# A change to a kernel

A Trainium2 kernel in raw Bass. Each change is traced through the code before it is run; then its result is given, and at the end why.

## The inputs

From the reference program:

~~~python
kernel_name = 'mk_flamingo_gated_d2_seqx_r2_5f6f96'
~~~

The reference program's inputs, by name, type and shape:

~~~text
x: float32 [8, 512, 512]
ctx_1024: float32 [8, 512, 512]
g_xattn: float32 [2]
g_ffn: float32 [2]
L0_xattn_Wq: float32 [512, 512]
L0_xattn_bq: float32 [512]
L0_xattn_Wk: float32 [512, 512]
L0_xattn_bk: float32 [512]
L0_xattn_Wv: float32 [512, 512]
L0_xattn_bv: float32 [512]
L0_xattn_Wo: float32 [512, 512]
L0_xattn_bo: float32 [512]
L0_ffn_w_gate: float32 [1536, 512]
L0_ffn_w_up: float32 [1536, 512]
L0_ffn_w_down: float32 [512, 1536]
L1_xattn_Wq: float32 [512, 512]
L1_xattn_bq: float32 [512]
L1_xattn_Wk: float32 [512, 512]
L1_xattn_bk: float32 [512]
L1_xattn_Wv: float32 [512, 512]
L1_xattn_bv: float32 [512]
L1_xattn_Wo: float32 [512, 512]
L1_xattn_bo: float32 [512]
L1_ffn_router_w: float32 [512, 8]
L1_ffn_router_b: float32 [8]
L1_ffn_w1: float32 [8, 512, 1024]
L1_ffn_b1: float32 [8, 1024]
L1_ffn_w2: float32 [8, 1024, 512]
L1_ffn_b2: float32 [8, 512]
~~~

## The kernel

This version passes the check below. Parts that the changes do not touch are left out, as marked.

~~~python
from contextlib import ExitStack
import numpy as np
import concourse.bass as bass
from concourse import mybir
F32 = mybir.dt.float32
F32R = mybir.dt.float32r
BF16 = mybir.dt.bfloat16
I16 = mybir.dt.int16
U16 = mybir.dt.uint16
I32 = mybir.dt.int32
U32 = mybir.dt.uint32
ALU = mybir.AluOpType
ACT = mybir.ActivationFunctionType
AX = mybir.AxisListType
P = 128
B, S, D = 8, 512, 512
T = B * S
NT = T // P
DT = D // P
ST = S // P
H, HD = 16, 32
HG = P // HD
G = H // HG
# ... lines 24 to 33 left out
    def sem(name):
        made.append(nc.alloc_semaphore(tag + name))
        return made[-1]
    return sem
def f32(ap):
# ... lines 39 to 44 stand in the diff
    keys_of = [(max(0, q - span), q + 1) if masked else (0, ST) for q in range(ST)]
    queries_of = [(k, min(ST, k + span + 1)) if masked else (0, ST) for k in range(ST)]
    NY = B * G
    PW = (span + 1) * P if masked else S
    with ExitStack() as ctx:
        def sb(name, shape, dt=F32):
            return ctx.enter_context(nc.sbuf_tensor(tag + name, shape, dt))
        def ps(name, shape, dt=F32):
            return ctx.enter_context(nc.psum_tensor(tag + name, shape, dt))
        sem = stage_semaphores(nc, ctx, tag)
        w_hi = sb("w_hi", [P, 3, DT, D], F32R)
        w_lo = sb("w_lo", [P, 3, DT, D], F32R)
        wo = sb("wo", [P, DT, D])
        bo_row = sb("bo_row", [P, D])
        ctx_raw = sb("ctx_raw", [P, DT, S])
        ctx_hi = sb("ctx_hi", [P, DT, S], F32R)
        ctx_lo = sb("ctx_lo", [P, DT, S], F32R)
        x_tile = sb("x_tile", [P, ST, D])
        ht_hi = sb("ht_hi", [P, DT, S], F32R)
        ht_lo = sb("ht_lo", [P, DT, S], F32R)
        qk_hi = sb("qk_hi", [P, 2, 2, S], F32R)
        qk_lo = sb("qk_lo", [P, 2, 2, S], F32R)
        NR = 3 * HD + 1
        q_stack = sb("q_stack", [P, 2, HG, S], F32R)
        k_stack = sb("k_stack", [P, 2, HG, S], F32R)
        v_sb = sb("v_sb", [P, ST, D])
        probs = sb("probs", [P, 2, HG, PW])
        negmax = sb("negmax", [P, HG, ST])
        negmax_t = sb("negmax_t", [HG * ST, P], F32R)
        sums = sb("sums", [P, S])
# ... lines 75 to 98 stand in the diff
            mask_row = sb("mask_row", [P, PW], BF16)
            cos_t = sb("cos_t", [P, S])
            sin_t = sb("sin_t", [P, S])
            swap = sb("swap", [P, 2, S])
# ... lines 103 to 107 left out
        psm = ps("psm", [P, 512])
# ... lines 109 to 143 left out
        s_nm_p = sem("s_nm_p")
        s_nm_t = sem("s_nm_t")
        s_st = sem("s_st")
# ... lines 147 to 152 stand in the diff
        s_o = sem("s_o")
        s_o_out = sem("s_o_out")
        s_res = [sem("s_res0"), sem("s_res1")]
# ... lines 156 to 158 left out
        s_ve_o = sem("s_ve_o")
        s_rstd_o = sem("s_rstd_o")
        s_nmr_o = sem("s_nmr_o")
# ... lines 162 to 168 stand in the diff
        MU = 2 if masked else 1
        STACK = 16 * 2 * 3 * HG
        NCONST = 16 * (7 + 3 * masked)
        M_STEPS = [range(0, 3), range(3, 6), range(6, 8), range(0)]
# ... lines 173 to 179 stand in the diff
        def fillers(b, g, k):
            y, ahead, behind = b * G + g, b + 1 < B, b > 0
            if k == 0:
                return [("qk", 2 * (y + 2) + Q), ("qk", 2 * (y + 2) + K)] if y + 2 < NY else []
            if (g, k) == (0, 1):
                return [("v", b * ST + 3)]
            if g == 1 and k in (1, 2):
                return [("t", (b + 1) * ST + 2 * k - 2), ("t", (b + 1) * ST + 2 * k - 1)] if ahead else []
            if (g, k) in O_STEPS:
                return [("o", (b - 1) * ST + O_STEPS.index((g, k)))] if behind else []
            if g == 3 and k:
                return [("v", (b + 1) * ST + k - 1)] if ahead else []
            return []
        order = [("t", t) for t in range(ST)] + [("qk", n) for n in range(4)] + [("v", t) for t in range(3)]
        for y in range(NY):
            for k in range(ST):
                order += fillers(y // G, y % G, k)
# ... lines 197 to 205 left out
        def _(sp):
            def rows_of(a, o):
                return a[o // ST, o % ST * P:(o % ST + 1) * P, :]
            def to_stack(y):
                for kind, dst, parts in ((Q, q_stack, (qk_hi, qk_hi, qk_lo)), (K, k_stack, (qk_hi, qk_lo, qk_hi))):
                    sp.wait_ge(s_lo, 2 * y + kind + 1)
                    for part, src in enumerate(parts):
                        for j in range(HG):
                            sp.dma_start(f32(dst[HD * part:HD * part + HD, y % 2, j, :]),
                                         f32(src[HD * j:HD * j + HD, y % 2, kind, :])).then_inc(s_stack[y % 2], 16)
            def maximum_rows(y):
                sp.wait_ge(s_nm_t, y + 1)
                row = f32(q_stack[3 * HD:NR, y % 2, :, :]).rearrange("r j (t q) -> r (j t) q", t=ST)
# ... lines 219 to 227 left out
            def load_residual(o):
# ... lines 229 to 232 left out
                    sp.wait_ge(s_bvo, 1)
                sp.dma_start(x_new[:, o % 2, :], rows_of(x_in, o)).then_inc(s_res[o % 2], 16)
            def store(o):
# ... lines 236 to 242 stand in the diff
                if m == 1:
                    load_ctx(0)
            loads = [(ident[:], consts["ident"]), (b_col[Q][:], cols["bq"]), (b_col[K][:], cols["bk"]),
                     (bv_col[:], cols["bv"]), (bo_row[:], bo_in), (gate_col[:], gate), (wo[:], w_in[3])]
            if masked:
# ... lines 248 to 254 left out
            for b in range(B):
                for g in range(G):
                    y, o = b * G + g, (b - 1) * ST
                    if b and g != 1:
                        load_residual(o + g)
                    if y + 1 < NY:
                        if y:
                            sp.wait_ge(s_st, y * ST * HG)
# ... lines 263 to 272 left out
                    if y + 1 < NY:
# ... lines 274 to 276 left out
                load_residual((B - 1) * ST + t)
                if t:
                    store((B - 1) * ST + t - 1)
# ... lines 280 to 286 stand in the diff
                sp.wait_ge(s_last, 17)
        @block.scalar
        def _(act):
            def context(b, d):
                act.wait_ge(s_ctx_in, (b + 1) * 16)
                if b and d == 0:
                    act.wait_ge(s_qk, 2 * b * G)
                    act.wait_ge(s_v, b * ST)
                act.activation(ctx_hi[:, d, :], ctx_raw[:, d, :], ACT.Copy).then_inc(s_ctx_hi, 1)
            def transposed(n):
                t = n % ST
                act.wait_ge(s_t, n + 1)
                act.activation(ht_hi[:, :, t * P:(t + 1) * P], bank("t", n).rearrange("p (d t) -> p d t", d=DT),
                               ACT.Copy).then_inc(s_ht_hi, 1)
            def queries_keys(n):
# ... lines 302 to 306 left out
                act.activation(dst, bank("qk", n), ACT.Identity,
                               bias=b_col[kind][:, y % G:y % G + 1]).then_inc(done, 1)
            def turned(n):
                y, kind = n // 2, n % 2
                act.wait_ge(s_rope, n + 1)
                act.activation(qk_hi[:, y % 2, kind, :], f32(qk_lo[:, y % 2, kind, :]), ACT.Copy).then_inc(s_hi, 1)
            def values(n):
                act.wait_ge(s_v, n + 1)
                if n >= ST:
                    act.wait_ge(s_pv, (n // ST * G - 1) * ST + n % ST + 1)
                act.activation(v_sb[:, n % ST, :], bank("v", n), ACT.Copy).then_inc(s_v_out, 1)
            def exponential(y, k, j):
                q0, q1 = queries_of[k]
# ... lines 320 to 325 stand in the diff
            def take_out(y):
                b, g = y // G, y % G
                act.wait_ge(s_pv, (y + 1) * ST)
                if y:
# ... lines 330 to 345 stand in the diff
                act.activation(w_hi[:, m], raw_of[m], ACT.Copy).then_inc(s_w_hi, 1)
            for d in range(DT):
                context(0, d)
# ... lines 349 to 351 left out
            act.activation(w_hi[:, 2], raw_of[2], ACT.Copy).then_inc(s_w_hi, 1)
            act.wait_ge(s_const, NCONST)
            act.activation(tanh_g[:], gate_col[:], ACT.Tanh).then_inc(s_tanh, 1)
# ... lines 355 to 361 left out
            def evacuate(b, g, k):
                y, n = b * G + g, 2 * (b * G + g + 2)
# ... lines 364 to 401 left out
        def _(pool):
# ... lines 403 to 406 left out
            def deviation(n):
                t = n % ST
                pool.wait_ge(s_ve, n + 1)
                pool.tensor_tensor(rstd[:, t:t + 1], ve[:, t:t + 1], halfneg[:], ALU.pow).then_inc(s_rstd, 1)
            def deviation_out(o):
                i = o % 2
                pool.wait_ge(s_ve_o, o + 1)
                pool.tensor_tensor(rstd_o[:, i:i + 1], ve_o[:, i:i + 1], halfneg[:], ALU.pow).then_inc(s_rstd_o, 1)
# ... lines 415 to 420 left out
            def normalise_heads(y, t):
                cut = slice(t * P, (t + 1) * P)
                slot = att_slot(y // G, y % G)
# ... lines 424 to 429 stand in the diff
            pool.wait_ge(s_setup, 2)
            for t in range(ST):
                deviation(t)
# ... lines 433 to 438 left out
                    turn(n)
            pool.wait_ge(s_bo, 2)
            for b in range(B):
# ... lines 442 to 475 stand in the diff
                add_bias((B - 1) * ST + t)
                deviation_out((B - 1) * ST + t)
        @block.vector
        def _(dve):
            def stats(n):
# ... lines 481 to 487 left out
                dve.tensor_scalar(ve[:, t:t + 1], mv[:, t, 1:2], EPS, None, ALU.add).then_inc(s_ve, 1)
            def normalise(n):
                t = n % ST
                dve.wait_ge(s_rstd, n + 1)
                dve.tensor_scalar(x_tile[:, t, :], x_tile[:, t, :], mv[:, t, 0:1], rstd[:, t:t + 1],
                                  ALU.subtract, ALU.mult).then_inc(s_hn, 1)
            def transposed_low(n):
                t = n % ST
                cut = (slice(None), slice(None), slice(t * P, (t + 1) * P))
# ... lines 497 to 499 left out
            def low(n):
# ... lines 501 to 505 left out
                else:
                    dve.scalar_tensor_tensor(dst, bank("qk", n), b_col[kind][:, y % G:y % G + 1], hi,
                                             ALU.add, ALU.subtract).then_inc(s_lo, 1)
# ... lines 509 to 514 left out
            def turn(n):
# ... lines 516 to 519 left out
                dve.tensor_tensor(lin, lin, swap[:, kind, :], ALU.add).then_inc(s_rope, 1)
            def maximum(y, i):
                q, j = i // 2, i % 2 * 2
                k0, k1 = keys_of[q]
                dve.wait_ge(s_pa, y * NM + i + 1)
                if masked:
                    for u in range(2):
                        tile = pa[:, u, k0 * P:k1 * P]
                        dve.tensor_tensor_reduce(tile, tile, mask_row[:, PW - (k1 - k0) * P:PW], 1.0, -3.0e38,
                                                 ALU.add, ALU.max, negmax[:, j + u, q:q + 1]).then_inc(s_max, 1)
                else:
                    dve.tensor_reduce(negmax[:, j:j + 2, q:q + 1], pa[:], AX.X, ALU.max).then_inc(s_max, 1)
            def maxima_to_rows(y):
                dve.wait_ge(s_nm_p, y + 1)
                if y:
                    dve.wait_ge(s_mrow[(y - 1) % 2], ((y - 1) // 2 + 1) * 16)
                dve.tensor_scalar(negmax_t[:], pa[0:HG * ST, 0, 0:P], -1.0, None, ALU.mult).then_inc(s_nm_t, 1)
# ... lines 537 to 543 stand in the diff
                dve.wait_ge(s_xb, o + 1)
                dve.scalar_tensor_tensor(x_new[:, i, :], bank("o", o), tanh_g[:], x_new[:, i, :],
                                         ALU.mult, ALU.add).then_inc(s_o_out, 1)
                dve.wait_ge(s_o_out, o + 1)
                dve.bn_stats(bn_o[:, i, :], x_new[:, i, :]).then_inc(s_bn_o, 1)
# ... lines 549 to 551 left out
                dve.tensor_scalar(ve_o[:, i:i + 1], mv_o[:, i, 1:2], EPS, None, ALU.add).then_inc(s_ve_o, 1)
            def out_scale(o):
                i = o % 2
                dve.wait_ge(s_rstd_o, o + 1)
                dve.scalar_tensor_tensor(nmr_o[:, i:i + 1], mv_o[:, i, 0:1], -1.0, rstd_o[:, i:i + 1],
                                         ALU.mult, ALU.mult).then_inc(s_nmr_o, 1)
# ... lines 558 to 564 stand in the diff
            for t in range(ST):
                stats(t)
            for t in range(ST):
# ... lines 568 to 570 left out
            dve.memset(f32(k_stack[3 * HD:NR]), 1.0).then_inc(s_setup, 1)
# ... lines 572 to 576 left out
            for g in range(G):
                dve.tensor_scalar(x_new[:, 0, g * P:(g + 1) * P], ident[:], 0.0, bv_col[:, g:g + 1],
                                  ALU.mult, ALU.add).then_inc(s_bv, 1)
            if masked:
# ... lines 581 to 596 left out
            for i in range(NM):
                maximum(0, i)
            maxima_to_rows(0)
            dve.wait_ge(s_bvo, 1)
            dve.tensor_tensor(bo_row[:], bo_row[:], po[:], ALU.add).then_inc(s_bo, 1)
            dve.wait_ge(s_bo, 1)
            dve.wait_ge(s_tanh, 1)
            dve.tensor_scalar(bo_row[:], bo_row[:], tanh_g[:], None, ALU.mult).then_inc(s_bo, 1)
            for b in range(B):
                ahead = b + 1 < B
                for g in range(G):
# ... lines 608 to 620 stand in the diff
                    if b and g:
                        out_stats(o + (0, 0, 1, 3)[g])
                    if g == 1 and ahead:
                        normalise((b + 1) * ST)
                        normalise((b + 1) * ST + 1)
                    if more:
                        maximum(y + 1, 3)
                    if later:
                        swap_halves(n + Q) if rope else low(n + Q)
                    if more:
                        maximum(y + 1, 4)
                    if later:
                        swap_halves(n + K) if rope else low(n + K)
                    if more:
                        maximum(y + 1, 5)
                    if g == 1 and ahead:
                        normalise((b + 1) * ST + 2)
# ... lines 638 to 643 stand in the diff
                    if g == 1 and ahead:
                        transposed_low((b + 1) * ST)
# ... lines 646 to 652 stand in the diff
                        out_max(o + 2)
                    if b >= 2 and g == 0:
                        out_max(o - 1)
# ... lines 656 to 663 stand in the diff
                    if rope and later:
                        turn(n + Q)
                        turn(n + K)
                        low(n + Q)
                        low(n + K)
                    if g == 0 and ahead:
# ... lines 670 to 675 left out
            for t in range(ST):
                invert_sums(NY - 1, t)
            out_max(last - 1)
            for o in range(last, NT):
# ... lines 680 to 684 left out
            if hmax_out is not None:
                dve.wait_ge(s_hmax, NT)
                dve.tensor_reduce(hmax_all[:], hmax[:], AX.X, ALU.max).then_inc(s_last, 1)
        @block.tensor
        def _(pe):
            def open_tile(kind, n):
                before = place[kind, n] - 2
                if before >= 0:
                    pe.wait_ge(*taken(*order[before]))
                return bank(kind, n)
            def three_passes(out, lhs, rhs, between):
                for d in range(DT):
                    (lh, ll), (rh, rl) = lhs(d), rhs(d)
                    for n, (l, r) in enumerate(((lh, rh), (lh, rl), (ll, rh))):
                        mm = pe.matmul(out, l, r, start=(d == 0 and n == 0), stop=(d == DT - 1 and n == 2))
# ... lines 700 to 702 left out
            def project_qk(n, between):
# ... lines 704 to 708 left out
                cut = slice(g * P, (g + 1) * P)
                three_passes(open_tile("qk", n), lambda d: (w_hi[:, kind, d, cut], w_lo[:, kind, d, cut]),
                             lambda d: (hi[:, d, :], lo[:, d, :]), between).then_inc(s_qk, 1)
            def project_v(n, between):
                cut = slice(n % ST * P, (n % ST + 1) * P)
                three_passes(open_tile("v", n), lambda d: (ctx_hi[:, d, cut], ctx_lo[:, d, cut]),
                             lambda d: (w_hi[:, 2, d, :], w_lo[:, 2, d, :]), between).then_inc(s_v, 1)
            def transpose(n, between):
                out = open_tile("t", n)
                pe.wait_ge(s_hn, n + 1)
                for d in range(DT):
                    mm = pe.transpose(out[:, d * P:(d + 1) * P], x_tile[:, n % ST, d * P:(d + 1) * P], ident[:])
                mm.then_inc(s_t, 1)
                between()
            def project_out(n, between):
                b, t = n // ST, n % ST
                out = open_tile("o", n)
                pe.wait_ge(s_norm, (b * G + G - 1) * ST + t + 1)
                for g in range(G):
                    mm = pe.matmul(out, att[:, att_slot(b, g), t * P:(t + 1) * P], wo[:, g, :],
# ... lines 729 to 731 left out
                mm.then_inc(s_o, 1)
            def score_max(y, i):
# ... lines 734 to 741 left out
                for u in range(2):
                    j = i % 2 * 2 + u
                    rows = slice(HD * j, HD * j + HD)
                    mm = pe.matmul(pa[:, u, k0 * P:k1 * P], qk_hi[rows, y % 2, Q, q * P:(q + 1) * P],
                                   qk_hi[rows, y % 2, K, k0 * P:k1 * P], start=True, stop=True)
                mm.then_inc(s_pa, 1)
            def transpose_maxima(y):
                pe.wait_ge(s_max, (y + 1) * NM * MU)
                pe.transpose(pa[0:HG * ST, 0, 0:P], negmax[:].rearrange("p j q -> p (j q)"), ident[:]).then_inc(s_nm_p, 1)
            def score(y, k, j):
# ... lines 752 to 756 left out
                if n >= 2:
                    pe.wait_ge(s_exp, n - 1)
                out = pst[:, n % 2, :]
                mm = pe.matmul(out[:, q0 * P:q1 * P], k_stack[0:NR, y % 2, j, k * P:(k + 1) * P],
                               q_stack[0:NR, y % 2, j, q0 * P:q1 * P], start=True, stop=not masked)
                if masked:
                    far = k + span < ST
                    mm = pe.matmul(out[:, k * P:(k + 1) * P], ident_b[:], masks[:, 1, :], start=False, stop=not far)
                    if far:
                        mm = pe.matmul(out[:, (q1 - 1) * P:q1 * P], ident_b[:], masks[:, 0, :],
                                       start=False, stop=True)
                mm.then_inc(s_st, 1)
            def value_products(y, k, with_ones):
                b, g = y // G, y % G
                q0, q1 = queries_of[k]
# ... lines 772 to 778 stand in the diff
                for j in range(HG):
                    h = g * HG + j
                    lhs = ones[:] if with_ones else v_sb[:, k, h * HD:(h + 1) * HD]
# ... lines 782 to 789 stand in the diff
                if t == 0:
                    pe.wait_ge(s_const, NCONST)
                transpose(t, nothing)
# ... lines 793 to 799 left out
            pe.wait_ge(s_bv, G)
            for g in range(G):
                mm = pe.matmul(po[:], x_new[:, 0, g * P:(g + 1) * P], wo[:, g, :], start=(g == 0), stop=(g == G - 1))
            mm.then_inc(s_bvo, 1)
# ... lines 804 to 808 left out
            for b in range(B):
                for g in range(G):
                    y = b * G + g
                    for k in range(ST):
                        maxima = iter(M_STEPS[k] if y + 1 < NY else ())
# ... lines 814 to 817 left out
                        before = (y, k - 1) if k else (y - 1, ST - 1)
# ... lines 819 to 821 left out
                        if k == 3 and y + 1 < NY:
                            transpose_maxima(y + 1)
                        if before[0] >= 0:
                            value_products(*before, False)
# ... lines 826 to 832 stand in the diff
                                project_qk(n, row_maxima)
                            if kind == "v":
                                project_v(n, row_maxima)
                            if kind == "t":
                                transpose(n, row_maxima)
# ... lines 838 to 845 stand in the diff
IT = I // P
QBLOCK = 32
QMAX_A = 2.0 ** 15 - 1.0
# ... lines 849 to 884 left out
def mlp_weights(nc, weights, ident_in, ident, gate_w, up_w, spill):
    with ExitStack() as ctx:
        def sb(name, shape, dt=F32):
            return ctx.enter_context(nc.sbuf_tensor("mw_" + name, shape, dt))
        sem = stage_semaphores(nc, ctx, "mw_")
# ... lines 890 to 899 left out
        pt = ctx.enter_context(nc.psum_tensor("mw_pt", [P, 2, 512], F32))
# ... lines 901 to 922 left out
        def where(b, m, c):
            if m == 2:
                return down_hi[:, c % 2], down_lo[:, c % 2]
            cut = bass.ds(b * (3 * P) + c * P, P)
            return tuple(w[:, :, cut] for w in (gate_w, up_w)[m])
        @block.sync
        def _(sp):
# ... lines 930 to 943 left out
        def _(dve):
# ... lines 945 to 948 left out
            with dve.Fori(0, RB) as b:
# ... lines 950 to 955 left out
                for n, (m, c) in enumerate(units):
# ... lines 957 to 959 left out
                    dve.tensor_reduce(amax[:, u, :], v, AX.X, ALU.max, apply_absolute_value=True).then_inc(s_amax, 1)
# ... lines 961 to 964 left out
                    dve.reciprocal(rstep[:, u, :], step[:, u, :]).then_inc(s_rstep, 1)
# ... lines 966 to 978 left out
        def _(pe):
            pe.wait_ge(s_ident, 16)
            with pe.Fori(0, RB) as b:
                for n in range(NU):
                    pe.wait_ge(s_wq, b * NU + n + 1)
                    pe.wait_ge(s_lo, b * NU + n + 1)
                    for d in range(DT):
                        mm = pe.transpose(pt[:, n % 2, d * P:(d + 1) * P], wq[:, n % 2, d * P:(d + 1) * P], ident[:])
                    mm.then_inc(s_pt, 1)
        @block.scalar
        def _(act):
            with act.Fori(0, RB) as b:
                for n, (m, c) in enumerate(units):
                    if m == 2:
                        before = b * 2 + c // 2 + 1 if c % 2 == 0 else b + 1
                        act.wait_ge(s_down[c % 2], before * 32)
                    passed(act, s_pt, b * NU + n + 1, s_passed_act)
                    hi, _ = where(b, m, c)
                    act.activation(hi, pt[:, n % 2, :].rearrange("p (d o) -> p d o", d=DT), ACT.Copy).then_inc(s_hi, 1)
def sigmoid_u16(dve, sig, out):
    return dve.tensor_scalar(out, sig, SIG_ONE, SIG_ONE - 1.0, ALU.mult, ALU.min)
def mlp_inner(nc, m, h_in, hmax_in, ident, weights, spill, silu_q, scale, inv, peak, peak_all, mix, find_scale):
    with ExitStack() as ctx:
        def sb(name, shape, dt=F32):
            return ctx.enter_context(nc.sbuf_tensor(f"mi{m}_" + name, shape, dt))
        sem = stage_semaphores(nc, ctx, f"mi{m}_")
# ... lines 1005 to 1021 left out
        pt = ctx.enter_context(nc.psum_tensor(f"mi{m}_pt", [P, 2, 512], F32))
        pm = ctx.enter_context(nc.psum_tensor(f"mi{m}_pm", [P, 4, 512], F32))
# ... lines 1024 to 1074 left out
        def _(sp):
# ... lines 1076 to 1096 left out
        def _(act):
            def widen(b, t):
                act.wait_ge(s_pt, b * ST + t + 1)
                act.wait_ge(s_int, b * ST + t + 3)
                act.activation(h_q[:, t % 2, :], h_int[:, t % 2, :], ACT.Copy).then_inc(s_q, 1)
            def hi(b, v, t):
                act.wait_ge(s_pt, b * ST + t + 3)
                act.activation(ht_hi[:, v, :, t * P:(t + 1) * P], pt[:, t % 2, :].rearrange("p (d t) -> p d t", d=DT),
                               ACT.Copy).then_inc(s_hi, 1)
            def silu_to_int(i):
# ... lines 1107 to 1110 left out
                act.activation(cells(b, n), raw[:, n % 2], ACT.Copy, scale=inv["silu"][:]).then_inc(s_silu_int, 1)
            def body(b, v, more, half):
                for n in range(IT):
# ... lines 1114 to 1118 left out
                    act.activation(out[:, n // 2 % 2, n % 2, :], pm[:, n % 4, :], ACT.Copy).then_inc(s_out, 1)
                    if more and n in WIDEN:
                        widen(b + 1, WIDEN.index(n))
                    if m == 1:
                        i = b * IT + n
                        if half == 0 and n % 2 == 0:
                            passed(act, s_raw[0], (b * (IT // 2) + n // 2 + 1) * 16, s_passed_act)
                            act.activation(cells(b, n), raw[:, 0], ACT.Copy, scale=inv["gate"][:]).then_inc(s_gate_int[0], 1)
# ... lines 1127 to 1147 left out
        def _(pool):
# ... lines 1149 to 1159 left out
        def _(dve):
# ... lines 1161 to 1231 left out
        def _(pe):
            def turn(b, t):
                pe.wait_ge(s_q, b * ST + t + 3)
                pe.wait_ge(s_lo, b * ST + t + 1)
                for d in range(DT):
                    mm = pe.transpose(pt[:, t % 2, d * P:(d + 1) * P], h_q[:, t % 2, d * P:(d + 1) * P], ident[:])
                mm.then_inc(s_pt, 1)
            def body(b, v, more, half):
                pe.wait_ge(s_lo, b * ST + ST + 2)
                for n in range(IT):
                    pe.wait_ge(s_out, b * IT + n + 1)
                    cut = slice(n * P, (n + 1) * P)
                    for d in range(DT):
                        ops = ((w_hi, ht_hi), (w_hi, ht_lo), (w_lo, ht_hi))
                        for p, (w, h) in enumerate(ops):
                            mm = pe.matmul(pm[:, n % 4, :], w[:, d, cut], h[:, v, d, :],
# ... lines 1248 to 1255 left out
def mlp_product(nc, spill, silu_q, scale, inv, peak, peak_all, mix, find_scale):
    with ExitStack() as ctx:
        def sb(name, shape, dt=F32):
            return ctx.enter_context(nc.sbuf_tensor("mp_" + name, shape, dt))
        sem = stage_semaphores(nc, ctx, "mp_")
# ... lines 1261 to 1278 left out
        def _(sp):
# ... lines 1280 to 1285 left out
        def _(act):
# ... lines 1287 to 1295 left out
        def _(dve):
# ... lines 1297 to 1318 left out
        def _(pool):
            pool.wait_ge(s_top, NPAIR + 1)
            pool.partition_all_reduce(peak_all[:, 0:1], peak[:, 0:1], P, bass.bass_isa.ReduceOp.max).then_inc(s_all, 1)
def mlp_down(nc, spill, silu_q, up_w, x_in, x_out, gate, scale, inv):
    with ExitStack() as ctx:
        def sb(name, shape, dt=F32):
            return ctx.enter_context(nc.sbuf_tensor("md_" + name, shape, dt))
        sem = stage_semaphores(nc, ctx, "md_")
# ... lines 1327 to 1335 left out
        x_new = sb("x_new", [P, 2, D])
        gate_col = sb("gate_col", [P, 1])
        tanh_g = sb("tanh_g", [P, 1])
        factor = sb("factor", [P, 1])
        pd = ctx.enter_context(nc.psum_tensor("md_pd", [P, 2, ST, 512], F32))
# ... lines 1341 to 1360 left out
        def _(sp):
# ... lines 1362 to 1391 left out
        def _(act):
# ... lines 1393 to 1402 left out
        def _(dve):
# ... lines 1404 to 1444 left out
        def _(pe):
            pe.wait_ge(s_wd, 32)
            with pe.Fori(0, B // 2) as bb:
                for v in range(2):
                    for c in range(NP):
# ... lines 1450 to 1452 left out
                        for t in range(ST):
                            cut = slice(t * P, (t + 1) * P)
                            for k in range(2):
                                i = 2 * c + k
                                ops = ((p_hi, 0), (p_hi, 1), (p_lo, 0))
                                for p, (lhs, part) in enumerate(ops):
                                    mm = pe.matmul(pd[:, v, t, :], lhs[:, c % 2, k, cut], wd[part][:, i, :],
                                                   start=(i == 0 and p == 0), stop=(i == IT - 1 and p == 2))
                        mm.then_inc(s_used, 1)
E_N = 8
# ... lines 1463 to 1467 left out
CT = 5
# ... lines 1469 to 1482 left out
def route(nc, h_in, router_w, router_b, gate, consts, tokens, token_of, slot_of, weight):
    with ExitStack() as ctx:
        def sb(name, shape, dt=F32):
            return ctx.enter_context(nc.sbuf_tensor("r_" + name, shape, dt))
        def ps(name, shape):
            return ctx.enter_context(nc.psum_tensor("r_" + name, shape, F32))
        sem = stage_semaphores(nc, ctx, "r_")
# ... lines 1490 to 1494 left out
        before = sb("before", [P, P])
        ones = sb("ones", [P, P])
# ... lines 1497 to 1499 left out
        gate_col = sb("gate_col", [P, 1])
        tanh_g = sb("tanh_g", [P, 1])
# ... lines 1502 to 1528 left out
        s_exp = sem("s_exp")
# ... lines 1530 to 1546 left out
        def _(sp):
# ... lines 1548 to 1560 left out
        def _(act):
# ... lines 1562 to 1572 left out
        def _(pe):
            def logits(bb, n):
# ... lines 1575 to 1579 left out
                for d in range(DT):
                    mm = pe.matmul(pl[:, v, t * E_N:(t + 1) * E_N], h_t[:, n % 2, d * P:(d + 1) * P], rw[:, d, :],
# ... lines 1582 to 1584 left out
            with pe.Fori(0, B // 2) as bb:
                for n in range(2 * ST):
# ... lines 1587 to 1590 left out
                    for d in range(DT):
                        mm = pe.transpose(pt[:, n % 2, d * P:(d + 1) * P], h[:, v, t, d * P:(d + 1) * P], ident[:])
# ... lines 1593 to 1603 left out
        def _(dve):
# ... lines 1605 to 1682 left out
        def _(pool):
# ... lines 1684 to 1689 left out
def experts(nc, h_in, w1, w2, b1, b2, ident_in, token_of, expert_out):
    rows = h_in.rearrange("b s d -> (b s) d")
    with ExitStack() as ctx:
        def sb(name, shape, dt=F32):
            return ctx.enter_context(nc.sbuf_tensor("e_" + name, shape, dt))
        sem = stage_semaphores(nc, ctx, "e_")
        HALF = CW // 2
# ... lines 1697 to 1715 left out
        pt = ctx.enter_context(nc.psum_tensor("e_pt", [P, 2, 512], F32))
        ph = ctx.enter_context(nc.psum_tensor("e_ph", [P, 2, 2, 512], F32))
        po = ctx.enter_context(nc.psum_tensor("e_po", [P, 2, 512], F32))
# ... lines 1719 to 1742 left out
        def load(sp, e):
            first = isinstance(e, int)
# ... lines 1745 to 1758 left out
        def _(sp):
# ... lines 1760 to 1772 left out
        def _(pool):
# ... lines 1774 to 1779 left out
            with pool.Fori(0, E_N) as e:
# ... lines 1781 to 1783 left out
                for half in range(2):
                    cut = slice(half * W2CUT, (half + 1) * W2CUT)
# ... lines 1786 to 1789 left out
        def _(act):
# ... lines 1791 to 1797 left out
            with act.Fori(0, E_N) as e:
# ... lines 1799 to 1801 left out
                for c in range(CE):
                    for f in range(FT):
# ... lines 1804 to 1810 left out
                        if c == 0 and f in (1, 3):
                            cut = slice(f // 2 * W2CUT, (f // 2 + 1) * W2CUT)
# ... lines 1813 to 1816 left out
        def _(dve):
            def put_index(n, c):
                dve.tensor_copy(index[:, c, :], token_of[:, bass.ds(n * CT, CT)]).then_inc(s_index, 1)
            def transposed(n, c):
                for s in range(CT):
                    cut = (slice(None), slice(None), slice(s * P, (s + 1) * P))
# ... lines 1823 to 1846 left out
        def _(pe):
            def transpose(n, c, e):
                pe.wait_ge(s_x[c], (e + 1) * (CT * 16))
                for s in range(CT):
                    pe.wait_ge(s_xt, n * CT + s + 1)
                    for d in range(DT):
                        mm = pe.transpose(pt[:, (c * CT + s) % 2, d * P:(d + 1) * P], x[:, c, s, d * P:(d + 1) * P], ident[:])
# ... lines 1854 to 1888 left out
        def sb(name, shape, dt=F32):
            return ctx.enter_context(nc.sbuf_tensor("c_" + name, shape, dt))
        sem = stage_semaphores(nc, ctx, "c_")
# ... lines 1892 to 2038 left out
~~~

## The check

Each version is built for the chip and then run in the instruction-level simulator with its race detector on. The run must end, and the outputs must be finite and agree with the reference within bounds. A version can fail by a data race, a semaphore race, a deadlock, NaN or inf, wrong values, a read of memory that it has not written, or a refusal by the build. The simulator fills memory that was never written with NaN and refuses most reads of bytes that still belong to an earlier tile.

## Change 1, to the kernel above

~~~diff
--- before.py
+++ after.py
@@ -39,6 +39,7 @@
     return ap.bitcast(F32)
 def attention(nc, layer, x_in, x_out, h_out, hmax_out, ctx_t, w_in, cols, bo_in, gate, consts):
     rope = masked = layer == 1
+    presum = not masked
     tag = f"a{layer}_"
     SCALE = float(HD) ** -0.5
     span = WINDOW // P
@@ -75,24 +76,32 @@
         att = sb("att", [P, G + 2, S])
         ones = sb("ones", [P, HD])
         ident = sb("ident", [P, P])
-        b_col = [sb("bq_col", [P, G]), sb("bk_col", [P, G])]
-        bv_col = sb("bv_col", [P, G])
-        gate_col = sb("gate_col", [P, 1])
-        tanh_g = sb("tanh_g", [P, 1])
+        small = sb("small", [P, 6 * ST + 4 * 2 + 4])
+        columns = iter(range(6 * ST + 4 * 2 + 4))
+        def few(n):
+            first = [next(columns) for _ in range(n)][0]
+            return small[:, first:first + n]
+        b_col = [few(G), few(G)]
+        bv_col = few(G)
+        gate_col = few(1)
+        tanh_g = few(1)
         bn = sb("bn", [P, ST, 6])
         mv = sb("mv", [P, ST, 2])
-        ve = sb("ve", [P, ST])
-        rstd = sb("rstd", [P, ST])
-        halfneg = sb("halfneg", [P, 1])
+        ve = few(ST)
+        rstd = few(ST)
+        halfneg = few(1)
         x_new = sb("x_new", [P, 2, D])
-        h_new = sb("h_new", [P, 2, D])
+        NH = 1 if presum else 2
+        h_new = sb("h_new", [P, NH, D])
+        if presum:
+            acc = sb("acc", [P, HG, S])
         bn_o = sb("bn_o", [P, 2, 6])
         mv_o = sb("mv_o", [P, 2, 2])
-        ve_o = sb("ve_o", [P, 2])
-        rstd_o = sb("rstd_o", [P, 2])
-        nmr_o = sb("nmr_o", [P, 2])
+        ve_o = few(2)
+        rstd_o = few(2)
+        nmr_o = few(2)
         hmax = sb("hmax", [P, NT])
-        hmax_all = sb("hmax_all", [P, 1])
+        hmax_all = few(1)
         if masked:
             ident_b = sb("ident_b", [P, P], BF16)
             masks = sb("masks", [P, 2, P], BF16)
@@ -147,6 +156,8 @@
         s_exp = sem("s_exp")
         s_pv = sem("s_pv")
         s_sums = sem("s_sums")
+        s_add_p = sem("s_add_p")
+        s_add_v = sem("s_add_v")
         s_po_out = sem("s_po_out")
         s_recip = sem("s_recip")
         s_norm = sem("s_norm")
@@ -162,7 +173,7 @@
         s_h = sem("s_h")
         s_hmax = sem("s_hmax")
         s_store_x = [sem("s_store_x0"), sem("s_store_x1")]
-        s_store_h = [sem("s_store_h0"), sem("s_store_h1")]
+        s_store_h = [sem(f"s_store_h{i}") for i in range(NH)]
         s_last = sem("s_last")
         block = ctx.enter_context(nc.Block())
         NM = 2 * ST
@@ -173,7 +184,12 @@
         SETUP = 8 if masked else 3
         Q, K = 0, 1
         O_STEPS = [(0, 3), (1, 3), (2, 1), (2, 3)]
-        H_STEPS = [(1, 2), (2, 2), (3, 0)]
+        H_STEPS = [(1, 2), (2, 2), (3, 1)]
+        ADDS_P, ADDS_V = 2 + HG + HG, 2
+        def added(y, k, j):
+            if k < 2:
+                return (s_add_p, y * ADDS_P + j + 1) if j < 2 else (s_add_v, y * ADDS_V + j - 1)
+            return s_add_p, y * ADDS_P + 2 + (k - 2) * HG + j + 1
         SWAP = [(i + HD // 2) % HD for i in range(HD)]
         raw_of = [att[:, 0:DT, :], v_sb[:],
                   probs[:].rearrange("p a j q -> p (a j q)")[:, 0:DT * D].rearrange("p (d q) -> p d q", d=DT)]
@@ -236,7 +252,7 @@
                 sp.wait_ge(s_o_out, o + 1)
                 sp.dma_start(rows_of(x_out, o), x_new[:, o % 2, :]).then_inc(s_store_x[o % 2], 16)
                 sp.wait_ge(s_h, o + 1)
-                sp.dma_start(rows_of(h_out, o), h_new[:, o % 2, :]).then_inc(s_store_h[o % 2], 16)
+                sp.dma_start(rows_of(h_out, o), h_new[:, o % NH, :]).then_inc(s_store_h[o % NH], 16)
             load_x(0)
             for m in range(3):
                 sp.dma_start(raw_of[m], w_in[m]).then_inc(s_w[m], 16)
@@ -280,7 +296,8 @@
             store(NT - 1)
             for i in range(2):
                 sp.wait_ge(s_store_x[i], NT // 2 * 16)
-                sp.wait_ge(s_store_h[i], NT // 2 * 16)
+            for i in range(NH):
+                sp.wait_ge(s_store_h[i], NT // NH * 16)
             if hmax_out is not None:
                 sp.wait_ge(s_last, 1)
                 sp.dma_start(hmax_out, hmax_all[:]).then_inc(s_last, 16)
@@ -320,6 +337,8 @@
                 n = (y * ST + k) * HG + j
                 if j == 0 and y * ST + k >= 2:
                     act.wait_ge(s_pv, y * ST + k - 1)
+                if presum and y * ST + k >= 2:
+                    act.wait_ge(*added(*divmod(y * ST + k - 2, ST), j))
                 act.wait_ge(s_st, n + 1)
                 act.activation(probs[:, k % 2, j, 0:(q1 - q0) * P], pst[:, n % 2, q0 * P:q1 * P],
                                ACT.Exp, scale=SCALE).then_inc(s_exp, 1)
@@ -330,16 +349,17 @@
                     act.wait_ge(s_norm, y * ST)
                 if b and (g >= 2 or b >= 2):
                     act.wait_ge(s_o, (b if g >= 2 else b - 1) * ST)
-                act.activation(sums[:], psm[:], ACT.Copy).then_inc(s_sums, 1)
+                if not presum:
+                    act.activation(sums[:], psm[:], ACT.Copy).then_inc(s_sums, 1)
                 act.activation(att[:, att_slot(b, g), :], po[:], ACT.Copy).then_inc(s_po_out, 1)
             def scaled(o):
                 i = o % 2
                 act.wait_ge(s_nmr_o, o + 1)
-                if o >= 2:
-                    act.wait_ge(s_store_h[i], o // 2 * 16)
+                if o >= NH:
+                    act.wait_ge(s_store_h[o % NH], o // NH * 16)
                     if hmax_out is not None:
-                        act.wait_ge(s_hmax, o - 1)
-                act.activation(h_new[:, i, :], x_new[:, i, :], ACT.Identity,
+                        act.wait_ge(s_hmax, o + 1 - NH)
+                act.activation(h_new[:, o % NH, :], x_new[:, i, :], ACT.Identity,
                                bias=nmr_o[:, i:i + 1], scale=rstd_o[:, i:i + 1]).then_inc(s_h, 1)
             for m in (Q, K):
                 act.wait_ge(s_w[m], 16)
@@ -424,6 +444,14 @@
                 pool.wait_ge(s_recip, y * ST + t + 1)
                 pool.wait_ge(s_po_out, y + 1)
                 pool.tensor_tensor(att[:, slot, cut], att[:, slot, cut], sums[:, cut], ALU.mult).then_inc(s_norm, 1)
+            def add_probs(y, k, j):
+                if k == 1 and j == 0 and y:
+                    pool.wait_ge(s_sums, y)
+                if k == 2 and j >= 2:
+                    pool.wait_ge(*added(y, 1, j))
+                pool.wait_ge(s_exp, (y * ST + k) * HG + j + 1)
+                pool.tensor_tensor(acc[:, j, :], probs[:, 0, j, :] if k == 1 else acc[:, j, :], probs[:, k % 2, j, :],
+                                   ALU.add).then_inc(s_add_p, 1)
             def add_bias(o):
                 pool.wait_ge(s_res[o % 2], (o // 2 + 1) * 16)
                 pool.tensor_tensor(x_new[:, o % 2, :], x_new[:, o % 2, :], bo_row[:], ALU.add).then_inc(s_xb, 1)
@@ -442,34 +470,40 @@
                 ahead = b + 1 < B
                 for g in range(G):
                     y, o = b * G + g, (b - 1) * ST
+                    if b >= 2 and g == 0:
+                        deviation_out(o - 1)
                     if g == 0 and ahead:
                         deviation((b + 1) * ST)
                         deviation((b + 1) * ST + 1)
-                    if b and g == 1:
-                        deviation_out(o)
-                    if b and g == 2:
-                        deviation_out(o + 1)
-                        add_bias(o + 2)
-                    if b and g == 3:
-                        add_bias(o + 3)
+                    if g == 1 and ahead:
+                        deviation((b + 1) * ST + 2)
+                        deviation((b + 1) * ST + 3)
+                    if b and g:
+                        deviation_out(o + g - 1)
+                    if b and g >= 2:
+                        add_bias(o + g)
                     if rope and y + 2 < NY:
                         turn(2 * (y + 2) + Q)
                         turn(2 * (y + 2) + K)
+                    if presum:
+                        add_probs(y, 1, 0)
+                        add_probs(y, 1, 1)
+                        for j in range(HG):
+                            add_probs(y, 2, j)
+                        if y:
+                            normalise_heads(y - 1, 0)
                     if g == 1 and ahead:
                         for d in range(DT):
                             context(b + 1, d)
                     if y:
-                        for t in range(ST):
+                        for t in range(1 if presum else 0, ST):
                             normalise_heads(y - 1, t)
-                    if g == 0 and ahead:
-                        deviation((b + 1) * ST + 2)
-                        deviation((b + 1) * ST + 3)
-                    if b and g == 0:
-                        add_bias(o)
-                    if b and g == 1:
-                        add_bias(o + 1)
-                    if b and g >= 2:
-                        deviation_out(o + g)
+                    if b and g < 2:
+                        add_bias(o + g)
+                    if presum:
+                        for j in range(HG):
+                            add_probs(y, 3, j)
+            deviation_out((B - 1) * ST - 1)
             for t in range(ST):
                 normalise_heads(NY - 1, t)
             for t in range(ST):
@@ -537,7 +571,14 @@
             def invert_sums(y, t):
                 cut = slice(t * P, (t + 1) * P)
                 dve.wait_ge(s_sums, y + 1)
-                dve.reciprocal(sums[:, cut], sums[:, cut]).then_inc(s_recip, 1)
+                if presum and y:
+                    dve.wait_ge(s_norm, (y - 1) * ST + t + 1)
+                dve.reciprocal(sums[:, cut], (psm if presum else sums)[:, cut]).then_inc(s_recip, 1)
+            def add_probs(y, j):
+                if y:
+                    dve.wait_ge(s_sums, y)
+                dve.wait_ge(s_exp, (y * ST + 1) * HG + j + 1)
+                dve.tensor_tensor(acc[:, j, :], probs[:, 0, j, :], probs[:, 1, j, :], ALU.add).then_inc(s_add_v, 1)
             def out_stats(o):
                 i = o % 2
                 dve.wait_ge(s_o, o + 1)
@@ -558,7 +599,7 @@
             def out_max(o):
                 if hmax_out is not None:
                     dve.wait_ge(s_h, o + 1)
-                    dve.tensor_reduce(hmax[:, o:o + 1], h_new[:, o % 2, :], AX.X, ALU.max,
+                    dve.tensor_reduce(hmax[:, o:o + 1], h_new[:, o % NH, :], AX.X, ALU.max,
                                       apply_absolute_value=True).then_inc(s_hmax, 1)
             dve.memset(ones[:], 1.0).then_inc(s_setup, 1)
             dve.memset(halfneg[:], -0.5).then_inc(s_setup, 1)
@@ -608,13 +649,13 @@
                     y, o = b * G + g, (b - 1) * ST
                     more, later = y + 1 < NY, y + 2 < NY
                     n = 2 * (y + 2)
+                    if more:
+                        for i in M_STEPS[0]:
+                            maximum(y + 1, i)
                     if b >= 2 and g == 0:
                         out_scale(o - 1)
                     if b and g == 3:
                         out_scale(o + 2)
-                    if more:
-                        for i in M_STEPS[0]:
-                            maximum(y + 1, i)
                     if g == 0 and ahead:
                         stats((b + 1) * ST)
                         stats((b + 1) * ST + 1)
@@ -638,6 +679,9 @@
                         normalise((b + 1) * ST + 3)
                     if b and g in (1, 2):
                         out_scale(o + g - 1)
+                    if presum:
+                        add_probs(y, 2)
+                        add_probs(y, 3)
                     if more:
                         for i in M_STEPS[2]:
                             maximum(y + 1, i)
@@ -646,7 +690,8 @@
                         transposed_low((b + 1) * ST + 1)
                     if y:
                         invert_sums(y - 1, 0)
-                        invert_sums(y - 1, 1)
+                        if not presum:
+                            invert_sums(y - 1, 1)
                     if b and g == 2:
                         out_stats(o + 2)
                     if b and g == 3:
@@ -656,8 +701,8 @@
                     if more:
                         maxima_to_rows(y + 1)
                     if y:
-                        invert_sums(y - 1, 2)
-                        invert_sums(y - 1, 3)
+                        for t in range(1 if presum else 2, ST):
+                            invert_sums(y - 1, t)
                     if g == 1 and ahead:
                         transposed_low((b + 1) * ST + 2)
                         transposed_low((b + 1) * ST + 3)
@@ -772,7 +817,8 @@
                 if not with_ones:
                     pe.wait_ge(s_exp, (y * ST + k + 1) * HG)
                     if k == 0:
-                        pe.wait_ge(s_sums, y)
+                        if not presum:
+                            pe.wait_ge(s_sums, y)
                         pe.wait_ge(s_po_out, y)
                     if g == 0:
                         pe.wait_ge(s_v_out, b * ST + k + 1)
@@ -782,8 +828,15 @@
                     mm = pe.matmul((psm if with_ones else po)[HD * j:HD * j + HD, q0 * P:q1 * P], lhs,
                                    probs[:, k % 2, j, 0:(q1 - q0) * P], start=(k == 0), stop=(k == ST - 1),
                                    skip_group_check=masked)
-                if with_ones:
+                if with_ones or presum:
                     mm.then_inc(s_pv, 1)
+            def sum_products(y):
+                pe.wait_ge(*added(y, ST - 1, HG - 1))
+                if y:
+                    pe.wait_ge(s_recip, y * ST)
+                for j in range(HG):
+                    mm = pe.matmul(psm[HD * j:HD * j + HD, :], ones[:], acc[:, j, :], start=True, stop=True)
+                mm.then_inc(s_sums, 1)
             def nothing():
                 pass
             for t in range(ST):
@@ -826,7 +879,7 @@
                         score(y, k, 2)
                         score(y, k, 3)
                         row_maxima()
-                        if before[0] >= 0:
+                        if before[0] >= 0 and not presum:
                             value_products(*before, True)
                         for kind, n in fillers(b, g, k):
                             if kind == "qk":
@@ -838,8 +891,13 @@
                             if kind == "o":
                                 project_out(n, row_maxima)
                         row_maxima()
+                        if presum and k == 0 and y:
+                            sum_products(y - 1)
             value_products(NY - 1, ST - 1, False)
-            value_products(NY - 1, ST - 1, True)
+            if presum:
+                sum_products(NY - 1)
+            else:
+                value_products(NY - 1, ST - 1, True)
             for t in range(ST):
                 project_out((B - 1) * ST + t, nothing)
 I = 1536
~~~

### Trace

**Step 1. The hunks, in order.**
- `presum = not masked`: layer 0 presums, layer 1 does not.
- `small` [P,36] replaces eleven small tensors through `few`. `h_new` becomes [P,NH,D] with NH=1 in layer 0. New `acc` [P,4,512].
- New semaphores `s_add_p` and `s_add_v`; `s_store_h` has NH entries.
- `H_STEPS` third entry (3,0) becomes (3,1). `added` maps (y,k,j) to a count.
- `store` and `scaled` index `h_new` by `o % NH`.
- `exponential` gains a wait on `added`.
- `take_out` drops the copy of `psm` in layer 0.
- Pool gains `add_probs`; its deviations, biases and normalisations move.
- DVE: `invert_sums` reads `psm`; `add_probs` is new; `out_scale` and the inverts move.
- PE: no `with_ones` pass in layer 0; `sum_products` per y; `s_pv` is incremented by the value pass.

**Step 2. Space.** `acc` adds 8192 B, so layer 0 is summed in bytes per partition.
- `w_hi`+`w_lo` 49152, `wo` 8192, `bo_row` 2048: 59392.
- Three ctx tensors 24576, `x_tile` 8192, `ht` 16384: 108544.
- `qk` 16384, stacks 32768, `v_sb` 8192, `probs` 16384: 182272.
- `negmax` 64, `negmax_t` 512, `sums` 2048, `att` 12288: 197184.
- `ones` 128, `ident` 512, `small` 144, `bn` 96, `mv` 32: 198096.
- `x_new` 4096, `h_new` 2048, `acc` 8192, `bn_o` 48, `mv_o` 16, `hmax` 128: 212624.

The Trainium skill's SBUF page leaves about 208 KiB, or 212992 B. Rounding 144, 48 and 16 up to 32-byte multiples adds 48, giving 212672. It fits with little to spare, unless unprinted lines allocate more in layer 0.

**Step 3. Do the columns overflow?** 4+4+4+1+1+4+4+1+2+2+2+1 = 30 of 36. Slices are disjoint, and each name is written as before.

**Step 4. Do the counts of `added` match issue order?** Pool issues (1,0),(1,1),(2,0..3),(3,0..3), ten per y. `y*10+j+1` gives 1,2; `y*10+2+(k-2)*4+j+1` gives 3..6 and 7..10. DVE issues j=2,3, giving `y*2+1`, `y*2+2`. They match.

**Step 5. Can an exponential overwrite probabilities still being read?** exp(0,2,0) overwrites slot 0 and waits `added(0,0,0)`, `s_add_p` 1, the add that read both slots. exp(0,3,2) waits `s_add_v` 1. exp(y,0,j) waits `added(y-1,2,j)`, and exp(y,1,j) waits `added(y-1,3,j)`. The PE reader is covered by `act.wait_ge(s_pv, y * ST + k - 1)`, now counted once per value pass.

**Step 6. Is `acc` ordered?** At k=1 Pool waits `s_sums >= y`, and DVE waits the same, so `sum_products(y-1)` has finished reading. At k=2, `s_exp` for (y,2,j) itself followed `added(y,0,j)`, so the first write is complete; j>=2 also waits explicitly. At k=3 nothing waits for the k=2 write: exp(y,3,j) waited only for the k=1 add. For y=0, add (0,3,0) reads `acc[:,0]` written four Pool instructions earlier by (0,2,0). The hazard named for Pool concerns partitions written by a different core; the Trainium skill's GPSIMD page says each core serves its own 16 partitions and begins the next instruction after finishing its share. Both instructions use the same 128 partitions, so each core reads its own earlier work. Whether the detector credits that is the open risk.

**Step 7. PSUM.** `sum_products(y)` waits `s_recip >= y*ST`, so all four reciprocals of y-1 have read `psm`. DVE reads after `s_sums >= y+1`. The four matmuls write partitions 32j to 32j+31, separate quadrants, each start and stop. Their operands are both fp32. `po` overwrite still waits `s_po_out`. The reciprocal overwrites `sums` only after `s_norm >= (y-1)*ST+t+1`, replacing the protection that the Act copy had. Pool touches no PSUM.

**Step 8. Can the middle of a trip deadlock?** Take y=5 (b=1, g=1).
- PE k=0 needs exps (5,0), which need Pool's (4,2) adds; then `sum_products(4)` needs Pool's (4,3,3), after normalisations of y=3 in Pool's trip 4. DVE inverts y=3 in its trip 4, from `sum_products(3)` at PE (4,0). No edge returns.
- Pool starts with deviations 10 and 11. Their statistics must precede this trip on DVE; those lines are left out. `deviation_out(0)` needs DVE `out_stats(0)`, which follows maxima 0..2 of PE k=0 and needs `add_bias(0)`, issued in Pool trip 4.
- DVE adds j=2,3 follow maxima 3..5, which PE gives at k=1, before exp(5,2,2) is required.
- Pool normalises (4,0) after the k=2 adds; DVE's invert follows maxima 6,7 of PE k=2. The rest follow `maxima_to_rows(6)`, fed by `transpose_maxima(6)` at k=3. Only exps of trip 6 need the k=3 adds.

For g=0, `project_out` at (0,3) needs normalisation t=0, now early; that closes too.

**Step 9. One `h_new` slot.** `scaled(o)` waits `s_store_h[0] >= o*16` and `s_hmax >= o`. Store DMAs cannot overlap, so the shared semaphore cannot be met by a mixture. In layer 0, SP's `load_residual(o+2)` must follow `store(o)`, and `store(o)` needs only `scaled(o)`, so no ring forms. Act's `scaled(o+2)` at (3,1) meets `out_scale(o+2)`, which now follows maxima 0..2 of k=0. The place of the g=0 `scaled`, and of some `out_max` calls, is not printed.

**Step 10. Output deviations.** g=1,2,3 give o, o+1, o+2; the next batch's g=0 gives o+3; for the last batch, `deviation_out((B-1)*ST-1)` after the loop. Each once, in order. It waits on `out_stats` of DVE's g=3 trip. Biases run o..o+3 likewise.

**Step 11. The ends.** At y=31 PE does the last value pass, then `sum_products(31)` on `s_add_p` 320. DVE inverts on `s_sums` 32, and Pool normalises. Final waits: `s_store_h[0]` 32*16, matching 32 stores. Layer 1 keeps `with_ones` increments and the `s_sums` copy; its moved deviations keep their order.

**Step 12. Weighing.** Values agree: summing four probability tiles before the ones product gives the same denominator, with fp32 rounding. No certain fault emerges. The riskiest access is Pool's k=3 read of `acc`, closed by per-core order on equal partitions rather than by a wait. Next are the little space to spare and the hidden placements. The forecast is a pass; if not, a data race on `acc` would be likeliest.

Verdict before the run: it passes the check (chance of passing: 71 in 100).

### Result

The version failed with a data race.

~~~text
RaceCondition: Single-core race (core 0)
READ(a0_acc) without proper synchronization with prior op WRITE(a0_acc) which is Pool instruction #19, but this READ is only synchronized with Pool instructions through #18.
Prior Instruction I-3610 :  PL TensorTensor wait:S[a0_s_exp]>=9 out=[dt.float32@a0_acc_set:[[2048, 128], [1, 512]]] in=[dt.float32@a0_acc_set:[[2048, 128], [1, 512]], dt.float32@a0_probs_set:[[4096, 128], [1, 512]]] op=AluOpType.add  update:S[a0_s_add_p]++1
Current Instruction I-3620 :  PL TensorTensor wait:S[a0_s_exp]>=13 out=[dt.float32@a0_acc_set:[[2048, 128], [1, 512]]] in=[dt.float32@a0_acc_set:[[2048, 128], [1, 512]], dt.float32@a0_probs_set+2048:[[4096, 128], [1, 512]]] op=AluOpType.add  update:S[a0_s_add_p]++1
~~~

## Trying a fix

Step 6 found this missing wait and step 12 named it as the risk. `I-3620` (`s_exp` >= 13) is Pool's add (0,3,0), which reads `a0_acc` written by `I-3610` (`s_exp` >= 9), the add (0,2,0). Queue order does not count; a wait on `added(y, 2, j)` must.

~~~diff
--- before.py
+++ after.py
@@ -448,6 +448,6 @@
                 if k == 1 and j == 0 and y:
                     pool.wait_ge(s_sums, y)
-                if k == 2 and j >= 2:
-                    pool.wait_ge(*added(y, 1, j))
+                if k == 3 or (k == 2 and j >= 2):
+                    pool.wait_ge(*added(y, k - 1, j))
                 pool.wait_ge(s_exp, (y * ST + k) * HG + j + 1)
                 pool.tensor_tensor(acc[:, j, :], probs[:, 0, j, :] if k == 1 else acc[:, j, :], probs[:, k % 2, j, :],
~~~

Each k=3 add now waits for `s_add_p` at `y * 10 + 3 + j`, the count its own k=2 add raises. That add stands earlier in Pool's queue, so no deadlock arises. The k=2 waits keep their counts; at j<2, `s_exp` follows the first add. No space is added. The remaining risk is a second fault behind this one, likely at a left-out placement around the single `h_new` slot. A pass is more likely than not. Chance of passing: 82 in 100.

The patched version passed the check.

The run confirms that the wait closes the reported race and that the rest of change 1 passes with it; the patched version was not run on a chip. The patch cures the fault that the check reported: the k=3 add now waits for the write it reads. Change 1 stays whole, and the printed code shows no other place to mend.

## Why change 1 failed

The deciding rule comes from the message: program order on Pool does not order a read after a write; a wait or an explicit drain must. Before the change layer 0 had no `acc`: the `with_ones` matmuls summed in `psm`, begun by `start=(k == 0)`.

On a chip the harm is unclear. Both operands start at partition 0, so each core reads what it wrote itself, four Pool instructions later. The Trainium skill's GPSIMD page states the stale read for a different core's partitions and does not promise that a core's own write has landed.

The trace in hindsight. Step 6 went wrong. It found the exact pair ("at k=3 nothing waits for the k=2 write") and then excused it: "each core reads its own earlier work". Step 12 called it "closed by per-core order on equal partitions rather than by a wait". That the race detector credits such order was assumed; step 6 had itself called it the open risk. The printed code spoke against it: the DVE `bn_stats` waits on `s_o_out` for the `x_new` write of its own engine. The check runs with its race detector on, and the skill page's remark about different cores is no promise for the same core.

Step 8's "Only exps of trip 6 need the k=3 adds" is also incomplete: `sum_products(5)`, issued in trip 6, waits for `added(5, 3, 3)`. Its deadlock conclusion is unaffected, and the patched version ran to its end. Step 1's "eleven small tensors" is a miscount: `few` replaces twelve, as the twelve terms of step 3's sum show; the total of 30 columns stands.

To carry over. When a change makes a Pool or VectorE instruction read what an earlier instruction of the same engine wrote, as an accumulation in place does, follow the read to an explicit drain or a semaphore wait that covers the latest write, including waits inherited through another engine. Count which increment that chain really reaches, and do not let queue order or equal partitions stand in for it.
